# A change to a kernel

A Trainium2 kernel in raw Bass. Each change is traced through the code before it is run; then its result is given, and at the end why.

## The inputs

The reference program's inputs, by name, type and shape:

~~~text
x: float32 [64, 128, 256]
ctx_1024: float32 [64, 128, 256]
mask_BxS2_ik0: int32 [64, 128]
mask_BxS2_bk0: bool [64, 128]
L0_attn_in_proj_w: float32 [1312, 256]
L0_attn_conv_w: float32 [512, 1, 4]
L0_attn_conv_b: float32 [512]
L0_attn_A_log: float32 [32]
L0_attn_Dp: float32 [32]
L0_attn_dt_bias: float32 [32]
L0_attn_norm_w: float32 [512]
L0_attn_out_proj_w: float32 [256, 512]
L0_xattn_Wq: float32 [256, 256]
L0_xattn_bq: float32 [256]
L0_xattn_Wk: float32 [256, 256]
L0_xattn_bk: float32 [256]
L0_xattn_Wv: float32 [256, 256]
L0_xattn_bv: float32 [256]
L0_ffn_Wr: float32 [256, 16]
L0_ffn_Wg: float32 [16, 256, 128]
L0_ffn_Wu: float32 [16, 256, 128]
L0_ffn_Wd: float32 [16, 128, 256]
L0_ffn_Sg: float32 [256, 256]
L0_ffn_Su: float32 [256, 256]
L0_ffn_Sd: float32 [256, 256]
L1_attn_w_qkv: float32 [256, 768]
L1_attn_w_proj: float32 [256, 256]
L1_xattn_ln_x_w: float32 [256]
L1_xattn_ln_x_b: float32 [256]
L1_xattn_ln_l_w: float32 [256]
L1_xattn_ln_l_b: float32 [256]
L1_xattn_Wq: float32 [256, 512]
L1_xattn_Wkv: float32 [256, 1024]
L1_xattn_q_scale: float32 [64]
L1_xattn_k_scale: float32 [64]
L1_xattn_Wo: float32 [512, 256]
L1_xattn_ln_o_w: float32 [256]
L1_xattn_ln_o_b: float32 [256]
L1_ffn_weight: float32 [256, 256]
~~~

## The kernel

This version passes the check below. Parts that the changes do not touch are left out, as marked.

~~~python
from contextlib import ExitStack
import numpy as np
import concourse.bass as bass
from concourse import mybir
F32 = mybir.dt.float32
BF16 = mybir.dt.bfloat16
F16 = mybir.dt.float16
I32 = mybir.dt.int32
U32 = mybir.dt.uint32
U8 = mybir.dt.uint8
ACT = mybir.ActivationFunctionType
ALU = mybir.AluOpType
AX = mybir.AxisListType
NB, T, D = 64, 128, 256
P = 128
DC = D // P
DI, NH, HP, NS, NCONV = 512, 32, 16, 128, 4
IC = DI // P
AH, AW = 16, 16
NG = AH // 4
NE, FF, FS = 16, 128, 256
XH, XW = 8, 64
KV = XH * XW
LN_EPS, RMS_EPS, L2_EPS, Q_EPS = 1e-5, 1e-5, 1e-12, 1e-8
MASK0 = 10000.0
NEG = -1e30
BLOCKED = -30000.0
ROUND = 1.5 * 2.0 ** 23
ROOM = NB * T + P
TILES = 2 * NB + NE
SPARE = NE * ROOM
DEEP = 8
TERMS = 8
ORDER = {
    1: {
        "SP": """
            Yc Ncb0 Mx Ncb1 Ncb2 Ncb3 Gm Ox Xm Dco Go
        """,
        "POOL": """
# ... lines 40 to 50 stand in the diff
            YcT Pt0 Zz Yk Yv Zzh Pt1 Ggu Gguh Mln1n Pt2 Ddt Pt3 Ppv Gdn Ppv0 Ppv1 Ppv2 Ppv3 Vip1 POT Vip1h Wln2n Nv0 Wq Dcum Nv1 Nv2 Nv3 Bbc Xs0 Fln3n
            BCB Fr Oss Opr Xs2 Oprh VxsT Frk
        """,
    },
    3: {
        "SP": """
            Ax Cc Kx Lm Tx To
        """,
        "POOL": """
            Ag Kx4c Kln5 Aln4 Kln6 Clnc Tlno Tln7 Klq1 Lp0 Lp1 Lp2 Clq0 Lp3 Klq2
        """,
        "DVE": """
            Kln5 Clnc Ax3 Aln4 Kln5n Kln6 Aln4n Lmr Kln6n Tlno Clncn Tx5 Tln7 Lm0 Lm1 Taq Klq1 Ak Lm2 Lm3 Lp0 Lp1 Klu1 Am0 Am1 Am2 Am3 Lp2 Tx6 Clq0 Lp3 At0 Lt0
            At2 Klq2 Clu0 Lt2 Aho Klu2 Ax4
        """,
        "ACT": """
            Aln4n Kln6n Clncn Lp0 Lp1 Klq1 Aq TaT Lp2 Lp3 KlT1 Am0 Clq0 Am1 Am2 Am3 At1 Klq2 At3 Lt1 AOT Lt3 AoT ClT0 KlT2 Llo Cla3 Kla4
        """,
        "PE": """
            Two Twoh Aln4n Ls0 Kln6n Aq Clncn Kla0 Kla0h Aqv Ak Cla1 Ls2 TaT As0 Ttern KlT1 Cla1h Lt0 As3 Lt1 Kla2 At0 At1 Kla2h At2 At3 Apv Apv0 Apv1 Apv2 Apv3
            Lt2 Lt3 AOT Lpv0 AoT ClT0 KlT2 Apr Lpv1 Cla3 Cla3h Kla4 Kla4h
        """,
    },
}
def two_layers(nc, x_d, ctx_d, m0_d, m1_d, w_in, conv_w, conv_b, a_log, d_p, dt_bias, norm_w, w_out,
               wq0, bq0, wk0, bk0, wv0, bv0, w_r, w_g, w_u, w_d, s_g, s_u, s_d, w_qkv, w_proj,
               lnx_w, lnx_b, lnl_w, lnl_b, wq1, wkv1, q_sc, k_sc, wo1, lno_w, lno_b, w_tern, out_d):
    routed_d = nc.dram_tensor("routed_rows", (SPARE + P, D), F32)
# ... lines 79 to 83 left out
    with ExitStack() as ctx:
        def sb(name, shape, dt=F32):
            return ctx.enter_context(nc.sbuf_tensor(name, shape, dt))
        SEM, PER, BASE = {}, {}, {}
        def signals(chain, engine, names):
            sem = ctx.enter_context(nc.semaphore(f"{chain}_{engine}"))
# ... lines 90 to 100 left out
        def at(name, b, k=1):
            return b * PER[name] + k + BASE[name]
        def done(eng, name, b, k=1):
            eng.wait_ge(SEM[name], at(name, b, k))
        def was(eng, name, b, k=1):
            if not isinstance(b, int) or b > 0:
                eng.wait_ge(SEM[name], at(name, b, k) - PER[name])
        def tell(ins, name, by=1):
            ins.then_inc(SEM[name], by)
# ... lines 110 to 151 left out
        before = sb("before", [P, 2, P], BF16)
# ... lines 153 to 161 left out
        def part(n):
            at_, room[0] = room[0], room[0] + n
            assert room[0] <= 21760, room
# ... lines 165 to 167 left out
        xa, xn0, xTm, xn2, xT2, xnF, xTf = part(D), part(D), part(D), part(D), part(D), part(D), part(D)
# ... lines 169 to 171 left out
        bcT, dts = cut(part(2 * T), 2), cut(part(8 * NH), 8)
# ... lines 173 to 176 left out
        xr, x1, x1r, x2 = part(D), part(D), part(D), part(D)
        ctx0, ctxT = part(D), cut(part(D), DC)
        QT0, KT0, V0 = cut(part(512), NG), cut(part(D), DC), part(AH * (AW + 1)).rearrange("p (h w) -> p h w", h=AH)
        S0, PT0 = (part(2048).rearrange("p (j g k) -> p j g k", j=4, g=NG) for _ in range(2))
        thf, hg, hh, xo = part(FS), part(FS), part(FS), part(D)
# ... lines 182 to 185 left out
        QT1, KT1, V1 = cut(part(512), NG), cut(part(D), DC), part(AH * (AW + 1)).rearrange("p (h w) -> p h w", h=AH)
# ... lines 187 to 208 left out
        stM, stX, stF, stA, stC, stK, stT = (sb(f"st{c}", [P, 6]) for c in "MXFACKT")
        mvM, mvX, mvF, mvA, mvC, mvK, mvT = (sb(f"mv{c}", [P, 6]) for c in "MXFACKT")
        ss0 = sb("ss0", [P, 4])
        mx0 = sb("mx0", [P, AH])
        rc0 = sb("rc0", [P, AH])
        rt = sb("rt", [P, 10, NE])
        rti = sb("rti", [P, 2, 8], U32)
# ... lines 216 to 220 left out
        mx1 = sb("mx1", [P, AH])
        rc1 = sb("rc1", [P, AH])
# ... lines 223 to 249 left out
        signals("N", "PE", "Yk:4")
        signals("N", "POOL", "diff:4")
        signals("O", "DVE", "y2 ssv x1")
        signals("O", "PE", "ss mamba")
# ... lines 254 to 266 left out
        signals("P", "DVE", "x2")
# ... lines 268 to 273 left out
        signals("G", "DVE", "slot hh xo")
# ... lines 275 to 285 left out
        signals("C", "DVE", "lnc_var lnc_xn latss0 kn0")
        signals("C", "PE", "lnc_Tps la1 kT0 la3")
        signals("C", "ACT", "lnc_T latsq0 klT0 Vl0")
        signals("C", "POOL", "lnc_rstd latr0")
        signals("K", "DVE", "ln5_var ln5_xn ln6_var ln6_xn latss1 qn latss2 kn1")
        signals("K", "PE", "ln6_Tps la0 qT la2 kT1 la4")
        signals("K", "ACT", "ln6_T latsq1 qlT latsq2 klT1 Vl1")
        signals("K", "POOL", "x4c ln5_rstd ln6_rstd latr1 latr2")
        signals("L", "DVE", "mrow1 mxl:4 part:4 PTlv:2")
        signals("L", "PE", "Sl:4 PTlps:4 PVl")
        signals("L", "ACT", "Pl:4 PTls:2 olT")
        signals("L", "POOL", "Pln:4")
        signals("T", "DVE", "lno_var fo x5 ln7_var xf aq x6")
        signals("T", "PE", "wo aqTps tern")
        signals("T", "ACT", "aqT")
        signals("T", "POOL", "lno_rstd ln7_rstd")
        links = {"M_DVE": 1, "D_DVE": 13, "V_DVE": 2, "W_DVE": 1, "P_DVE": 2, "F_DVE": 4, "G_DVE": 5, "A_DVE": 5, "C_DVE": 1, "K_DVE": 2, "T_DVE": 7,
                 "M_POOL": 2, "W_POOL": 2, "F_POOL": 2, "A_POOL": 1, "C_POOL": 2, "K_POOL": 4, "T_POOL": 2}
        steps = {}
        for n, per in links.items():
            if per:
                sig(f"link_{n}", per)
                steps[n] = 0
        for n in ("passed_DVE", "passed_Pool", "w_first", "w_small", "w_later", "pads", "consts", "dve_setup", "act_setup", "pe_setup", "plan", "table", "turn",
                  "tails", "phase_PE", "phase_DVE", "phase_ACT", "phase_POOL"):
            sig(n, 0)
        def link(eng, name, b, ins, bare=False):
# ... lines 313 to 318 stand in the diff
        def weave(engine, phase, chains):
            come_to = {c: next(g, None) for c, g in chains.items()}
            for token in ORDER[phase][engine].split():
                c, step = token[0], token[1:]
                if c in come_to:
                    assert come_to[c] == step, (engine, phase, token, come_to)
                    come_to[c] = next(chains[c], None)
            assert not any(come_to.values()), (engine, phase, come_to)
            for n in steps:
                if n.endswith("_" + engine) and n[0] in chains:
                    assert steps[n] == links[n], (n, steps[n], links[n])
                    steps[n] = 0
        def program(eng, engine, phase, stages, between=None, apart=0):
            def body(n, first, last):
                weave(engine, phase, {c: chain(n - k if isinstance(n, int) else n + (-k)) for c, chain, k in stages if first <= k <= last})
            depth = 1 + max(k for _, _, k in stages)
            for n in range(depth):
                body(n, 0, n)
                if between:
                    between(n)
            for n in range(depth, apart):
                body(n, 0, depth - 1)
                between(n)
            with eng.Fori(max(depth, apart), NB) as i:
                body(i, 0, depth - 1)
            for n in range(NB, NB + depth - 1):
                body(n, n - NB + 1, depth - 1)
        def met(eng, me, k):
            eng.sem_inc(SEM[f"phase_{me}"], 1)
            for other in ("PE", "DVE", "ACT", "POOL"):
                if other != me:
                    eng.wait_ge(SEM[f"phase_{other}"], k)
        def entry(eng, what, tile, most):
            return nc.values_load_multi_w_load_instructions(table[0:1, what, bass.ds(tile, 1)], engines=[eng.engine], min_val=0, max_val=most)[1][0]
        def zeros_behind(eng, experts):
            ends = nc.values_load_multi_w_load_instructions(tail[0:1, experts[0]:experts[-1] + 1], engines=[eng.engine], min_val=0, max_val=SPARE - P)[1]
            for behind in ends:
                eng.dma_start(routed_d[bass.ds(behind, P), :], zero).then_inc(SEM["tails"], 16)
# ... lines 357 to 362 left out
        def _(sp):
            n_w = 0
            def load(dst, src, slow=False):
                nonlocal n_w
                sp.dma_start(dst, src, allow_slow_non_contiguous=slow).then_inc(SEM["w_first"], 16)
                n_w += 16
            def chunks(dst, src):
                load(dst[:, :, :], src.rearrange("(c p) n -> p c n", p=P))
            chunks(Win, w_in)
            chunks(Wout, w_out)
            for dst, src in ((Wq0, wq0), (Wk0, wk0), (Wv0, wv0), (Wr, w_r), (Wt, w_tern)):
                chunks(dst, src)
# ... lines 375 to 380 left out
            def M(b):
                yield "x"
                was(sp, "ln1_xn", b)
                tell(sp.dma_start(xa, rows(x_d, b)), "xa_in", 16)
# ... lines 385 to 388 left out
            def N(b):
                for j in range(4):
# ... lines 391 to 393 left out
                    was(sp, "Yk", b, j + 1)
                    heads8 = cum_d[bass.ds(b, 1), 8 * j:8 * j + 8, :].rearrange("a h t -> (a h t)")
                    tell(sp.dma_start(Ew[j], heads8.partition_broadcast(P)), f"wide{j}", 16)
            def O(b):
                yield "x"
                was(sp, "x1", b)
# ... lines 400 to 418 left out
            def later(n):
                def fetched(dst, src):
                    sp.dma_start(dst, src).then_inc(SEM["w_later"], 16)
# ... lines 422 to 425 left out
                if n < 8:
                    rows_, cols, src = slice(for_ * P, (for_ + 1) * P), slice(n % 2 * FF, (n % 2 + 1) * FF), (w_g, w_u)[n % 2]
                    fetched(Wgu[:, half_, for_, cols], src[half_, rows_, :].rearrange("e p f -> p e f"))
# ... lines 429 to 434 left out
                elif n < 19:
                    dst, src = ((Wp1, w_proj), (Wql, wq1), (Wkvl, wkv1), (Wol, wo1))[n - 15]
                    fetched(dst[:, :, :], src.rearrange("(c p) n -> p c n", p=P))
# ... lines 438 to 443 left out
            sp.wait_ge(SEM["xo_out"], at("xo_out", NB, 0))
            sp.wait_ge(SEM["meta_out"], at("meta_out", NB, 0))
            sp.wait_ge(SEM["scattered"], at("scattered", NB, 0))
# ... lines 447 to 460 left out
            sp.wait_ge(SEM["xo_out"], at("xo_out", NB, 0))
            sp.wait_ge(SEM["meta_out"], at("meta_out", NB, 0))
# ... lines 463 to 490 left out
            sp.wait_ge(SEM["out_done"], at("out_done", NB, 0))
        @block.gpsimd
        def _(pool):
# ... lines 494 to 530 left out
            def rstd(n, mv, b, c):
                done(pool, f"{n}_var", b)
                link(pool, c, b, g.tensor_tensor(mv[:, 2:3], mv[:, 1:2], eps[:, 0:1], ALU.add))
                tell(g.tensor_tensor(mv[:, 3:4], mv[:, 2:3], half_pow[:, 0:1], ALU.pow), f"{n}_rstd")
            def centre(n, mv, b, c):
                done(pool, f"{n}_var", b)
                link(pool, c, b, g.tensor_tensor(mv[:, 2:3], mv[:, 1:2], eps[:, 0:1], ALU.add))
                link(pool, c, b, g.tensor_tensor(mv[:, 3:4], mv[:, 2:3], half_pow[:, 0:1], ALU.pow), bare=True)
                tell(g.tensor_scalar(mv[:, 5:6], mv[:, 0:1], mv[:, 3:4], -1.0, ALU.mult, ALU.mult), f"{n}_rstd")
            def M(b):
                yield "ln1"
                centre("ln1", mvM, b, "M_POOL")
            def N(b):
                for n, j in enumerate((0, 1, 2, 3)):
# ... lines 545 to 548 left out
                    tell(g.tensor_tensor(E8[j], E8[j], cums[:, 8 * j:8 * j + 8].unsqueeze(2).broadcast_to([P, 8, T]), ALU.subtract), "diff")
# ... lines 550 to 559 left out
            def W(b):
                yield "ln2"
                centre("ln2", mvX, b, "W_POOL")
                yield "x1r"
                was(pool, "x2", b)
                tell(g.tensor_tensor(x1r, x1, bv0b[:, :], ALU.add), "x1r")
            def F(b):
                yield "ln3"
                centre("ln3", mvF, b, "F_POOL")
            def G(b):
                yield "sc"
                done(pool, "slot", b)
                pool.sem_inc(SEM["passed_Pool"], 1)
# ... lines 573 to 578 left out
            def group(j):
                for s in range(DEEP):
                    row = entry(pool, 1, j * DEEP + s, SPARE + (TILES - 1) * P)
                    pool.wait_ge(SEM["ye"], j * DEEP + (s + 1))
                    pool.sem_inc(SEM["passed_Pool"], 1)
# ... lines 584 to 591 left out
            def A(b):
# ... lines 593 to 595 left out
                pool.sem_inc(SEM["passed_Pool"], 1)
# ... lines 597 to 601 left out
            def unit(k, c, b):
                yield f"lq{k}"
                done(pool, f"latss{k}", b)
                link(pool, c, b, g.tensor_tensor(l2[:, k, :], l2[:, k, :], half_pow[:, :], ALU.pow), bare=True)
                tell(g.tensor_scalar(l2[:, k, :], l2[:, k, :], 1.0 / L2_EPS, None, ALU.min), f"latr{k}")
            def C(b):
                yield "lnc"
                rstd("lnc", mvC, b, "C_POOL")
                yield from unit(0, "C_POOL", b)
            def K(b):
# ... lines 612 to 619 left out
                yield from unit(1, "K_POOL", b)
                yield from unit(2, "K_POOL", b)
            def L(b):
                for n, k in enumerate(SCORED):
# ... lines 624 to 626 left out
                    tell(g.tensor_tensor(both, both, part_of[:, 2 * k:2 * k + 2].unsqueeze(2).broadcast_to([P, 2, 2 * T]), ALU.mult), "Pln")
            def T_(b):
                yield "lno"
                rstd("lno", mvT, b, "T_POOL")
                yield "ln7"
                rstd("ln7", mvT, b, "T_POOL")
            program(pool, "POOL", 3, (("A", A, 0), ("C", C, 1), ("K", K, 1), ("L", L, 2), ("T", T_, 3)))
        @block.vector
        def _(dve):
            v = nc.vector
            dve.wait_ge(SEM["w_first"], counts["w_first"])
            dve.wait_ge(SEM["w_small"], counts["w_small"])
            dve.wait_ge(SEM["consts"], 1)
            v.memset(zero, 0.0)
            for c in range(IC):
                v.tensor_scalar(Wout[:, c, :], Wout[:, c, :], normw[:, c:c + 1], None, ALU.mult)
            dve.wait_ge(SEM["act_setup"], 1)
            v.tensor_scalar(Aneg[:, :], Aneg[:, :], -1.0, None, ALU.mult)
            v.tensor_scalar(base[:, :], iota[:, :], float(ROOM), None, ALU.mult)
            for k in range(2):
                v.tensor_reduce(par[:, k:k + 1], ident[:, :].rearrange("p (a s w) -> p a s w", s=2, w=AW)[:, :, k, :], AX.XY, ALU.add)
            v.tensor_scalar(qks[:, 0:1], qks[:, 0:1], qks[:, 1:2], 8.0, ALU.mult, ALU.mult).then_inc(SEM["dve_setup"], 1)
            dve.wait_ge(SEM["dve_setup"], 1)
            for j in range(4):
                v.memset(mask_w[32 * j:32 * j + 1, :], MASK0)
            v.tensor_scalar(par[:, :], par[:, :], AW ** -0.5, None, ALU.mult).then_inc(SEM["dve_setup"], 1)
            dve.wait_ge(SEM["dve_setup"], 2)
            v.tensor_scalar(bq0s[:, :, 0], bqk0[:, 0, :], par[:, 0:1], None, ALU.mult)
# ... lines 655 to 661 stand in the diff
                tell(v.bn_aggr(mv[:, 0:2], st[:, :]), f"{n}_var")
                yield then
                done(dve, f"{n}_rstd", b)
                tell(v.scalar_tensor_tensor(dst, src, mv[:, 0:1], mv[:, 3:4].broadcast_to([P, D]), ALU.subtract, ALU.mult), f"{n}_xn")
            def scores(b, banks, S, mx, n, c):
                for j in range(4):
                    yield f"m{j}"
                    done(dve, f"S{n}", b, j + 1)
                    pj = banks[j][:, :].rearrange("p (g k) -> p g k", g=NG)
                    largest = v.tensor_reduce(mx[:, 4 * j:4 * j + 4], pj, AX.X, ALU.max, negate=True)
                    if j < 2:
                        link(dve, c, b, largest)
                        tell(v.tensor_tensor(S[:, j, :, :], pj, mx[:, 4 * j:4 * j + 4].unsqueeze(2).broadcast_to([P, NG, T]), ALU.add), f"S{n}max")
                    else:
                        tell(largest, f"S{n}max")
            def evac(b, banks, PT, n):
                for j in (0, 2):
                    yield f"t{j}"
                    done(dve, f"PT{n}ps", b, j + 1)
                    tell(v.tensor_copy(PT[:, j, :, :], banks[j][:, :].rearrange("p (g q) -> p g q", g=NG)), f"PT{n}v")
            def headout(b, bank, rc, o, c):
                pv = bank[:, :].rearrange("p (h w) -> p h w", w=32)
                link(dve, c, b, v.reciprocal(rc[:, :].unsqueeze(2), pv[:, :, AW:AW + 1]))
                return v.tensor_tensor(o.rearrange("p (h w) -> p h w", w=AW), pv[:, :, 0:AW],
                                       rc[:, :].unsqueeze(2).broadcast_to([P, AH, AW]), ALU.mult)
            across = lambda t: t.rearrange("p (h w) -> p h w", w=AW)
            pairs = lambda t: t.rearrange("p (i k w) -> p i k w", k=4, w=HP)[:, :, 0:4:3, :]
# ... lines 689 to 730 stand in the diff
                done(dve, "conv_th", b)
                tell(v.scalar_tensor_tensor(th0, th0, 1.0, xc, ALU.add, ALU.mult), "xs2")
                yield "xdt"
                done(dve, "xsT", b)
                done(dve, "a", b)
                was(dve, "Yk", b, 4)
                tell(v.tensor_tensor(pairs(xdt), Q[1][:, :].rearrange("p (i k w) -> p i k w", k=2, w=HP),
                                     dts[:, 6, :].rearrange("p (i k) -> p i k", k=2).unsqueeze(3).broadcast_to([P, NH // 2, 2, HP]), ALU.mult), "xdt")
            def B(b):
                yield "cb"
                done(dve, "CB", b)
                tell(v.tensor_tensor(Q[4][:, 3 * T:4 * T], Q[4][:, 2 * T:3 * T], triu[:, :], ALU.mult), "cbm")
            def Z(b):
                yield "gz"
                done(dve, "tz", b)
                was(dve, "yg", b)
                tell(v.scalar_tensor_tensor(gz, tz, 1.0, Q[1][:, :], ALU.add, ALU.mult), "gz")
            def N(b):
                for j in range(4):
                    yield f"m{j}"
                    done(dve, "E", b, j + 1)
                    done(dve, "cbm", b)
                    tell(v.tensor_tensor(E8[j], E8[j], Q[4][:, 3 * T:4 * T].unsqueeze(1).broadcast_to([P, 8, T]), ALU.mult), "M")
            def O(b):
                yield "y"
                done(dve, "Yk", b, 4)
                done(dve, "xs2", b)
                for c in range(IC):
                    o = slice(c * T, (c + 1) * T)
                    last = v.scalar_tensor_tensor(y2[:, o], th0[:, o], Dch[:, c:c + 1], Q[3][:, o], ALU.mult, ALU.add)
                tell(last, "y2")
                yield "ss"
                done(dve, "ss", b)
                tell(v.tensor_scalar(ss0[:, 1:2], Q[3][:, D:D + 1], 4.0 / DI, 16.0 * RMS_EPS, ALU.mult, ALU.add), "ssv")
                yield "x1"
                done(dve, "mamba", b)
                done(dve, "rms", b)
                done(dve, "xr_in", b, 16)
                was(dve, "x1r", b)
                was(dve, "ln2_xn", b)
                tell(v.scalar_tensor_tensor(x1, Q[3][:, 0:D], ss0[:, 2:3], xr, ALU.mult, ALU.add), "x1")
            def Y(b):
                yield "k"
                done(dve, "v0", b)
                was(dve, "S0", b, 4)
                tell(v.tensor_tensor(KT0, cut(Q[2][:, 0:D], DC), bqk0[:, 1, :].unsqueeze(2).broadcast_to([P, DC, T]), ALU.add), "k0c")
# ... lines 777 to 783 stand in the diff
                    yield f"m{j}"
                    done(dve, "S0", b, j + 1)
                    tell(v.tensor_reduce(mx0[:, 4 * j:4 * j + 4], banks[j][:, :].rearrange("p (g k) -> p g k", g=NG), AX.X, ALU.max, negate=True), "S0max")
            def P_(b):
# ... lines 788 to 795 stand in the diff
            cell = [0]
            def plane(n, rows_=NE):
                cell[0] += n
                return planned[0:rows_, cell[0] - n:cell[0]]
            step = [0]
            def then(ins):
                step[0] += 1
                ins.then_inc(SEM["table"], 1)
                dve.wait_ge(SEM["table"], step[0])
            count, tiles, lower, skip = plane(NE), plane(NE), plane(NE), plane(NE)
            row, row128, expert = plane(TILES, 1), plane(TILES, 1), plane(TILES, 1)
            def ends():
                then(v.tensor_copy(tail[:, :], base[0:1, :]))
                dve.sem_inc(SEM["plan"], 1)
                then(v.scalar_tensor_tensor(count, iota[0:NE, :], -float(ROOM), base[0:NE, :], ALU.mult, ALU.add))
                then(v.tensor_scalar(tiles, count, 127.0, 1.0 / P, ALU.add, ALU.mult))
                then(v.tensor_scalar(tiles, tiles, -63.5 / P, None, ALU.add))
                then(v.tensor_scalar(tiles, tiles, ROUND, ROUND, ALU.add, ALU.subtract))
                then(v.scalar_tensor_tensor(lower, before[0:NE, 0, 0:NE], -1.0, tiles, ALU.add, ALU.mult))
                then(v.tensor_reduce(upto[0:NE, 0:1], lower, AX.X, ALU.add, negate=True))
                then(v.tensor_scalar(over[0:NE, :], tile_no[:, :], upto[0:NE, 0:1], None, ALU.is_ge))
                then(v.tensor_scalar(skip, tiles, -float(P), float(ROOM), ALU.mult, ALU.add))
                then(v.tensor_tensor(skip, skip, ident[0:NE, 0:NE], ALU.mult))
                then(v.tensor_reduce(upto[0:NE, 1:2], skip, AX.X, ALU.add))
                dve.sem_inc(SEM["turn"], 1)
                then(v.tensor_scalar(row128, tile_no[0:1, :], float(P), None, ALU.mult))
            def tiles_of():
                dve.wait_ge(SEM["turn"], 2)
                then(v.tensor_tensor(row, Q[0][0:1, 0:TILES], row128, ALU.add))
                then(v.tensor_copy(table[:, 1, :], row))
                then(v.tensor_scalar(row, row, float(SPARE), None, ALU.min))
                then(v.tensor_copy(table[:, 0, :], row))
                then(v.tensor_scalar(expert, Q[0][0:1, TILES:2 * TILES], float(NE - 1), None, ALU.min))
# ... lines 829 to 861 stand in the diff
                    ends()
# ... lines 863 to 868 stand in the diff
                yield "xo"
                done(dve, "down", b)
                was(dve, "xo_out", b, 16)
                tell(v.tensor_tensor(xo, Q[7][:, D:2 * D], x2, ALU.add), "xo")
            program(dve, "DVE", 1, (("M", M, 0), ("D", D_, 0), ("B", B, 0), ("V", V, 0), ("Z", Z, 1), ("N", N, 1), ("O", O, 1), ("Y", Y, 2), ("W", W, 2), ("X", X, 2), ("P", P_, 3), ("F", F, 3), ("G", G, 4)))
            met(dve, "DVE", 1)
            def gate(t, s):
                done(dve, "eth", t)
                tell(v.scalar_tensor_tensor(ehg[s % 4], eth[s % 4], 1.0, Q[2 + s % 2][:, 0:FF], ALU.add, ALU.mult), "ehg")
                done(dve, "ehg", t)
                tell(v.scalar_tensor_tensor(ehh[s % 4], Q[2 + s % 2][:, FF:2 * FF], 0.5, ehg[s % 4], ALU.mult, ALU.mult), "ehh")
            def outcome(t, s):
                done(dve, "edown", t)
                if not isinstance(t, int):
                    dve.wait_ge(SEM[f"ye_out{s}"], t * 2 + (-2 * s))
                elif t >= DEEP:
                    dve.wait_ge(SEM[f"ye_out{s}"], 16 * (t // DEEP))
                tell(v.tensor_copy(ye[s], Q[6 + s % 2][:, 0:D]), "ye")
            def group(j):
                for s in range(DEEP):
                    gate(j * DEEP + s, s)
                    if not isinstance(j, int) or j > 0 or s >= 3:
                        outcome(j * DEEP + (s - 3), (s - 3) % DEEP)
            group(0)
            group(1)
            with dve.Fori(2, TILES // DEEP) as j:
                group(j)
# ... lines 896 to 901 left out
            v.reciprocal(wscale[:, 2:3], wscale[:, 1:2]).then_inc(SEM["dve_setup"], 1)
# ... lines 903 to 911 left out
            def A(b):
# ... lines 913 to 917 left out
                link(dve, "A_DVE", b, v.scalar_tensor_tensor(x3, y1, weights[:, 0:1], x2s, ALU.mult, ALU.add))
# ... lines 919 to 921 left out
                yield from norm("ln4", x3, xn4, stA, mvA, "A_DVE", b, "ln4n")
# ... lines 923 to 925 left out
                yield from scores(b, banks, S1, mx1, 1, "A_DVE")
                yield from evac(b, (Q[1], None, Q[0], None), PT1, 1)
# ... lines 928 to 940 left out
            def unit(k, n, dst, bank, b):
                yield f"lu{k}"
                done(dve, f"latr{k}", b)
                tell(v.tensor_tensor(lheads(dst), lheads(bank[:, :]), l2[:, k, :].unsqueeze(2).broadcast_to([P, XH, XW]), ALU.mult), n)
            def C(b):
                yield "lnc"
                done(dve, "ctx1_in", b, 16)
                yield from norm("lnc", ctx1, xnc, stC, mvC, "C_DVE", b, "lncn")
                yield from total(0, sqc, b)
                yield from unit(0, "kn0", kn[:, 0, :], Q[3], b)
            def K(b):
                yield "ln5"
                done(dve, "x4", b)
                yield from norm("ln5", x4, l5, stK, mvK, "K_DVE", b, "ln5n")
                yield "ln6"
                done(dve, "ln5_xn", b)
                yield from norm("ln6", l5, xn6, stK, mvK, "K_DVE", b, "ln6n")
                yield from total(1, sql, b)
                yield from unit(1, "qn", qn, Q[4], b)
                yield from total(2, sql, b)
                yield from unit(2, "kn1", kn[:, 1, :], Q[4], b)
            def L(b):
                yield "mr"
                done(dve, "mask1_in", b, 16)
                tell(v.tensor_scalar(mrow1[:, :, 0:T], mask1i[:, :].bitcast(U8).unsqueeze(1).broadcast_to([P, 2, T]), -NEG, NEG, ALU.mult, ALU.add), "mrow1")
# ... lines 966 to 969 left out
                for n, k in enumerate(SCORED):
# ... lines 971 to 973 left out
                    tell(v.reciprocal(part_of[:, 2 * k:2 * k + 2], den[:, 2 * k:2 * k + 2]), "part")
# ... lines 975 to 978 left out
            def T_(b):
                J = lambda ins, bare=False: link(dve, "T_DVE", b, ins, bare)
                yield "lno"
                done(dve, "wo", b)
                J(v.bn_stats(stT[:, :], Q[7][:, 0:D]), bare=True)
# ... lines 984 to 993 left out
                J(v.bn_stats(stT[:, :], x5), bare=True)
# ... lines 995 to 999 left out
                J(v.tensor_reduce(am[:, 0:1], xf, AX.X, ALU.max, apply_absolute_value=True))
                J(v.tensor_scalar(am[:, 0:1], am[:, 0:1], Q_EPS, None, ALU.add))
                J(v.reciprocal(am[:, 1:2], am[:, 0:1]))
                J(v.tensor_scalar(xf, xf, am[:, 1:2], 127.0, ALU.mult, ALU.mult))
                J(v.tensor_scalar(xf, xf, 127.0, -128.0, ALU.min, ALU.max))
# ... lines 1005 to 1012 left out
        def _(act):
            s_ = nc.scalar
            def load(dst, src, slow=False):
                act.dma_start(dst, src, allow_slow_non_contiguous=slow).then_inc(SEM["w_small"], 16)
# ... lines 1017 to 1019 left out
            for dst, src, c in ((convb, conv_b, IC), (normw, norm_w, IC)):
                load(dst[:, :], src.rearrange("(c p) -> p c", p=P), slow=True)
            for dst, src in ((Aneg, a_log), (dtb, dt_bias)):
                load(dst[:, :], src.partition_broadcast(P))
# ... lines 1024 to 1031 left out
            for k, src in enumerate((bq0, bk0)):
                load(bqk0[:, k, :], src.rearrange("(c p) -> p c", p=P), slow=True)
            load(bv0b[:, :], bv0.partition_broadcast(P))
            assert counts["loaded"] == counts["w_small"]
# ... lines 1036 to 1044 left out
                    for c in range(DC):
                        last = s_.activation(dst[:, c, :], pt[:, c, :], ACT.Identity, bias=wb[:, 1, c:c + 1], scale=wb[:, 0, c:c + 1])
                    tell(last, f"{n}_T")
            def normal(n, src, dst, mv, b):
                done(act, f"{n}_rstd", b)
                tell(s_.activation(dst, src, ACT.Identity, bias=mv[:, 5:6], scale=mv[:, 3:4]), f"{n}_xn")
            def softmax(b, banks, S, mx, n):
                for j in range(4):
                    yield f"m{j}"
                    done(act, f"S{n}max", b, j + 1)
                    if j < 2:
                        last = s_.activation(S[:, j, :, :], S[:, j, :, :], ACT.Exp)
                    else:
                        for g in range(NG):
                            last = s_.activation(S[:, j, g, :], banks[j][:, g * T:(g + 1) * T], ACT.Exp, bias=mx[:, 4 * j + g:4 * j + g + 1])
                    tell(last, f"P{n}")
            def evac(b, banks, PT, n, js=(1, 3)):
                for j in js:
                    yield f"t{j}"
                    done(act, f"PT{n}ps", b, j + 1)
                    tell(s_.activation(PT[:, j, :, :], cut(banks[j][:, :], NG), ACT.Copy), f"PT{n}s")
            def M(b):
                yield "ln1"
                normal("ln1", xa, xn0, mvM, b)
                yield "ln1n"
                was(act, "z", b)
                copyT("ln1", Q[0], xTm, b)
            def D_(b):
# ... lines 1073 to 1078 stand in the diff
                done(act, "cumps", b)
                was(act, "cum_out", b, 16)
                was(act, "diff", b, 4)
                tell(s_.activation(cums, Q[0][:, 2 * T + NH:2 * T + 2 * NH], ACT.Copy), "cums")
                tell(s_.activation(cumT[0:NH, :], Q[0][0:NH, 3 * T:4 * T], ACT.Copy), "cumT")
            def B(b):
                yield "bc"
                done(act, "bc", b)
                tell(s_.activation(bcT, cut(Q[4][:, 0:2 * T], 2), ACT.Copy), "bcT")
            def V(b):
                yield "cv"
                done(act, "ip1", b)
                was(act, "xs2", b)
                for c in range(IC):
                    last = s_.activation(xc[:, c * T:(c + 1) * T], Q[1][:, c * T:(c + 1) * T], ACT.Identity, bias=convb[:, c:c + 1], scale=convw[:, c, NCONV - 1:])
                tell(last, "conv0")
                yield "cth"
                done(act, "conv", b)
                was(act, "y2", b)
                tell(s_.activation(th0, xc, ACT.Tanh, scale=0.5), "conv_th")
            def Z(b):
                yield "tz"
                done(act, "z", b)
                tell(s_.activation(tz, Q[1][:, :], ACT.Tanh, scale=0.5), "tz")
            def N(b):
                yield "e0"
                done(act, "diff", b, 1)
                tell(s_.activation(Ew[0], Ew[0], ACT.Abs), "gap")
# ... lines 1107 to 1127 left out
            def Y(b):
# ... lines 1129 to 1134 left out
                tell(s_.activation(V0[:, :, 0:AW], Q[2][:, D:2 * D].rearrange("p (h w) -> p h w", w=AW), ACT.Copy), "v0c")
            def W(b):
                yield "ln2"
                normal("ln2", x1, xn2, mvX, b)
                yield "ln2n"
                copyT("ln2", Q[2], xT2, b)
# ... lines 1141 to 1143 left out
                src = cut(Q[2][:, D:2 * D], DC)
                dst = QT0.rearrange("p (c k) q -> p c k q", k=2)
                for k in range(2):
                    for c in range(DC):
                        last = s_.activation(dst[:, c, k, :], src[:, c, :], ACT.Identity, bias=bq0s[:, c, k:k + 1], scale=par[:, k:k + 1])
# ... lines 1149 to 1161 left out
            def P_(b):
                yield from evac(b, (Q[5], Q[6], Q[5], Q[6]), PT0, 0, range(4))
# ... lines 1164 to 1166 left out
            def F(b):
                yield "ln3"
                was(act, "scattered", b, 32)
                normal("ln3", x2, xnF, mvF, b)
                yield "ln3n"
                copyT("ln3", Q[7], xTf, b)
# ... lines 1173 to 1209 left out
            def A(b):
# ... lines 1211 to 1215 left out
                src = cut(Q[1][:, 0:D], DC)
                dst = QT1.rearrange("p (c k) q -> p c k q", k=2)
                for k in range(2):
                    last = s_.activation(dst[:, :, k, :], src, ACT.Copy, scale=par[:, k:k + 1])
                tell(last, "q1c")
                tell(s_.activation(V1[:, :, 0:AW], Q[1][:, D:2 * D].rearrange("p (h w) -> p h w", w=AW), ACT.Copy), "v1c")
                yield from softmax(b, banks, S1, mx1, 1)
                yield from evac(b, (None, Q[2], None, Q[1]), PT1, 1)
# ... lines 1224 to 1286 left out
        def _(pe):
# ... lines 1288 to 1300 left out
            def transposes(out, src, n):
                for c in range(n):
                    last = nc.tensor.transpose(out[:, c * P:(c + 1) * P], src[:, c * P:(c + 1) * P], ident[:, :])
# ... lines 1304 to 1307 left out
            def lnT(n, src, bank, b, idle=0):
                awake(bank[:, 0:D], idle)
                done(pe, f"{n}_xn", b)
                tell(transposes(bank, src, DC), f"{n}_Tps")
            def across_heads(bank, W, src):
                for k in range(DC):
                    last = dot(bank[:, k * T:(k + 1) * T], lambda c: W[:, c, k * P:(k + 1) * P], lambda c: src[:, c, :])
# ... lines 1315 to 1327 left out
            def values(b, bank, PT, V, n, by="vsvs"):
                for j in range(4):
                    yield f"pv{j}"
                    done(pe, f"PT{n}{by[j]}", b, by[:j + 1].count(by[j]))
                    for g in range(NG):
                        h = 8 * (g // 2) + 2 * j + g % 2
                        last = mm(bank[32 * (h % 4):32 * (h % 4) + AW + 1, h // 4 * T:(h // 4 + 1) * T], V[:, h, :], PT[:, j, g, :], start=True, stop=True)
                tell(last, f"PV{n}")
            def M(b):
                yield "ln1n"
                was(pe, "cumT", b)
                lnT("ln1", xn0, Q[0], b)
            def D_(b):
# ... lines 1341 to 1346 left out
                mm(Q[0][:, 2 * T + NH:2 * T + 2 * NH], triu[:, :], dts[:, 7, :], start=True, stop=True)
                tell(mm(Q[0][0:NH, 3 * T:4 * T], dts[:, 7, :], triu[:, :], start=True, stop=True), "cumps")
# ... lines 1349 to 1379 left out
            def N(b):
                for j in range(4):
                    yield f"v{j}"
                    if j == 0:
                        done(pe, "xdt", b)
                        was(pe, "x1", b)
# ... lines 1386 to 1391 left out
                    tell(last, "Yk")
            def O(b):
                yield "ss"
                done(pe, "sq", b)
                tell(dot(Q[3][:, D:D + 1], lambda c: sq0[:, c * T:(c + 1) * T], lambda c: ones[:, 0:1], IC), "ss")
# ... lines 1397 to 1399 left out
                last = yield from halves("pr", Q[3][:, 0:D], lambda c: yg[:, c * T:(c + 1) * T], lambda c: Wout[:, c, :], IC)
# ... lines 1401 to 1411 left out
            def W(b):
# ... lines 1413 to 1415 left out
                lnT("ln2", xn2, Q[2], b)
# ... lines 1417 to 1419 left out
            def X(b):
                banks = (Q[5], Q[6], Q[5], Q[6])
                def mask(banks, js):
                    for j in js:
                        r = slice(32 * j, 32 * j + 32)
                        mm(banks[j][:, :].rearrange("p (g k) -> p g k", g=NG), mask_w[r, :], mrow[r, :].unsqueeze(1).broadcast_to([32, NG, T]), start=True, stop=False)
                yield "s0"
                was(pe, "x2", b)
# ... lines 1428 to 1434 left out
            def P_(b):
# ... lines 1436 to 1443 left out
                yield "pv"
                done(pe, "PT0s", b, 3)
                done(pe, "v0c", b)
                yield from values(b, Q[5], PT0, V0, 0, "ssss")
# ... lines 1448 to 1450 left out
            def F(b):
                yield "ln3n"
                was(pe, "xo", b)
                lnT("ln3", xnF, Q[7], b)
# ... lines 1455 to 1462 left out
            def G(b):
# ... lines 1464 to 1475 left out
                done(pe, "hh", b)
                tell(dot(Q[7][:, D:2 * D], lambda c: hh[:, c * P:(c + 1) * P], lambda c: Wsd[:, c, :]), "down")
# ... lines 1478 to 1530 left out
            def A(b):
                banks = (Q[0], Q[1], Q[2], Q[0])
                def mask(banks, js):
                    for i in range(4):
                        k = slice(32 * i, 32 * i + 32)
                        for j in js:
                            r = slice(32 * j, 32 * j + 32)
                            mm(banks[j][:, :].rearrange("p (g k) -> p g k", g=NG)[:, :, k], causal[r, i, :],
                               eye32[r, :].unsqueeze(1).broadcast_to([32, NG, 32]), start=i == 0, stop=False)
# ... lines 1540 to 1550 left out
                yield "s0"
# ... lines 1552 to 1564 left out
                yield "pv"
                done(pe, "PT1s", b)
                yield from values(b, Q[2], PT1, V1, 1)
# ... lines 1568 to 1576 left out
            def C(b):
# ... lines 1578 to 1583 left out
                last = yield from halves("la1", Q[3][:, :], con, lambda c: Wkvl[:, c, 0:KV])
# ... lines 1585 to 1590 left out
                last = yield from halves("la3", Q[3][:, :], con, lambda c: Wkvl[:, c, KV:2 * KV])
                tell(last, "la3")
            def K(b):
# ... lines 1594 to 1599 left out
                last = yield from halves("la0", Q[4][:, :], lat, lambda c: Wql[:, c, :])
# ... lines 1601 to 1606 left out
                last = yield from halves("la2", Q[4][:, :], lat, lambda c: Wkvl[:, c, 0:KV])
# ... lines 1608 to 1613 left out
                last = yield from halves("la4", Q[4][:, :], lat, lambda c: Wkvl[:, c, KV:2 * KV])
                tell(last, "la4")
            def L(b):
# ... lines 1617 to 1627 left out
                yield "s0"
# ... lines 1629 to 1643 left out
                for u in range(2):
                    yield f"pv{u}"
# ... lines 1646 to 1659 left out
            def T_(b):
                yield "wo"
                done(pe, "olT", b)
                last = yield from halves("wo", Q[7][:, 0:D], lambda c: olT[:, c, :], lambda c: Wol[:, c, :], IC)
# ... lines 1664 to 1681 left out
def kernel(**inputs):
    import numpy as _np
    import concourse.bacc as _bacc
    from concourse import mybir as _mybir
    from concourse.bass_utils import run_bass_kernel_spmd as _run
# ... lines 1687 to 1701 left out
~~~

## The check

Each version is built for the chip and then run in the instruction-level simulator with its race detector on. The run must end, and the outputs must be finite and agree with the reference within bounds. A version can fail by a data race, a semaphore race, a deadlock, NaN or inf, wrong values, a read of memory that it has not written, or a refusal by the build. The simulator fills memory that was never written with NaN and refuses most reads of bytes that still belong to an earlier tile.

## Change 1, to the kernel above

~~~diff
--- before.py
+++ after.py
@@ -40,11 +40,11 @@
             Nd0 Nd1 Mln1 Nd2 Nd3 Wln2 Gsc Fln3 Osq Oyg Wx1r Orms
         """,
         "DVE": """
-            Mln1 Wln2 Gtop Gslot Nm0 Zgz Yk Ghg Ddt Nm1 Dsp Dsp6 Dsp4 Dsp2 Gxo Dsp0 Pho Nm2 Fln3 Nm3 Vcv1 Oy Vcv2 Xm0 Xm1 Oss Vcv3 Fr Vxs2 Xm2 Xm3
+            Mln1 Mln1v Wln2 Wln2v Gtop Gwt Gslot Gsb Gsn Nm0 Zgz Yk Ghg Ghh Ddt Nm1 Dsp Dsr Dss Dsz Ds7 Ds6 Ds5 Ds4 Ds3 Ds2 Ds1 Gxo Ds0 Dsd Dsa Pho Phm Phx Nm2 Fln3 Fln3v Nm3 Vcv1 Oy Vcv2 Xm0 Xm1 Oss Vcv3 Fr Fri Frs Frb Vxs2 Xm2 Xm3
             Vxdt Bcb Ox1
         """,
         "ACT": """
-            YcT Ne0 Pt0 Nf0 Ne1 Ztz Mln1 Nf1 Gth Mln1n Pt1 Pt2 Dab Ne2 Pt3 Wln2 Xmr POT Yv Nf2 Ne3 Wln2n Nf3 Vcv Dcum Wq Bbc Fln3 Fln3n Xm0 Xm1 Vcth
+            YcT Ne0 Pt0 Nf0 Ne1 Ztz Mln1 Nf1 Gth Mln1n Pt1 Pt2 Dab Dae Ne2 Pt3 Wln2 Xmr POT Yv Nf2 Ne3 Wln2n Nf3 Vcv Dcum Wq Bbc Fln3 Fln3n Xm0 Xm1 Vcth
             Frx Xm2 Xm3
         """,
         "PE": """
@@ -313,6 +313,14 @@
             steps[name] += 1
             assert steps[name] <= links[name], name
             ins.then_inc(SEM[f"link_{name}"], 1)
+            eng.wait_ge(SEM[f"link_{name}"], at(f"link_{name}", b, steps[name]))
+            if bare:
+                eng.sem_inc(SEM[f"passed_{eng.engine.name}"], 1)
+        def cue(name, ins):
+            steps[name] += 1
+            assert steps[name] <= links[name], name
+            ins.then_inc(SEM[f"link_{name}"], 1)
+        def heed(eng, name, b, bare=False):
             eng.wait_ge(SEM[f"link_{name}"], at(f"link_{name}", b, steps[name]))
             if bare:
                 eng.sem_inc(SEM[f"passed_{eng.engine.name}"], 1)
@@ -655,7 +663,9 @@
             v.tensor_scalar(bq0s[:, :, 1], bqk0[:, 0, :], par[:, 1:2], None, ALU.mult).then_inc(SEM["dve_setup"], 1)
             dve.wait_ge(SEM["dve_setup"], 3)
             def moments(n, src, st, mv, c, b):
-                link(dve, c, b, v.bn_stats(st[:, :], src), bare=True)
+                cue(c, v.bn_stats(st[:, :], src))
+                yield f"{n}v"
+                heed(dve, c, b, bare=True)
                 tell(v.bn_aggr(mv[:, 0:2], st[:, :]), f"{n}_var")
             def norm(n, src, dst, st, mv, c, b, then):
                 link(dve, c, b, v.bn_stats(st[:, :], src), bare=True)
@@ -689,42 +699,55 @@
             def M(b):
                 yield "ln1"
                 done(dve, "xa_in", b, 16)
-                moments("ln1", xa, stM, mvM, "M_DVE", b)
+                yield from moments("ln1", xa, stM, mvM, "M_DVE", b)
             def D_(b):
-                J = lambda ins, bare=False: link(dve, "D_DVE", b, ins, bare)
+                J = lambda ins: cue("D_DVE", ins)
                 yield "dt"
                 done(dve, "dt", b)
                 tell(v.tensor_tensor(dts[:, 0, :], Q[0][:, 2 * T:2 * T + NH], dtb[:, :], ALU.add), "dt_pre")
                 yield "sp"
                 done(dve, "dt_exp", b)
-                u = dts[:, 1, :]
+                u, s, z, tail_of = (dts[:, k, :] for k in range(1, 5))
                 J(v.scalar_tensor_tensor(dts[:, 5, :], u, 2.0, u, ALU.add, ALU.max))
+                yield "sr"
+                heed(dve, "D_DVE", b)
                 J(v.reciprocal(dts[:, 5, :], dts[:, 5, :]))
-                s, z, tail_of = dts[:, 2, :], dts[:, 3, :], dts[:, 4, :]
+                yield "ss"
+                heed(dve, "D_DVE", b)
                 J(v.tensor_tensor(s, u, dts[:, 5, :], ALU.mult))
+                yield "sz"
+                heed(dve, "D_DVE", b)
                 J(v.tensor_tensor(z, s, s, ALU.mult))
+                yield f"s{TERMS - 1}"
+                heed(dve, "D_DVE", b)
                 J(v.tensor_scalar(tail_of, z, 2.0 / (2 * TERMS - 1), None, ALU.mult))
                 for k in range(TERMS - 2, 0, -1):
-                    if k % 2 == 0:
-                        yield f"sp{k}"
+                    yield f"s{k}"
+                    heed(dve, "D_DVE", b)
                     J(v.scalar_tensor_tensor(tail_of, tail_of, 2.0 / (2 * k + 1), z, ALU.add, ALU.mult))
-                yield "sp0"
+                yield "s0"
+                heed(dve, "D_DVE", b)
+                J(v.scalar_tensor_tensor(tail_of, tail_of, 2.0, s, ALU.add, ALU.mult))
+                yield "sd"
+                heed(dve, "D_DVE", b)
                 was(dve, "xdt", b)
-                J(v.scalar_tensor_tensor(tail_of, tail_of, 2.0, s, ALU.add, ALU.mult))
                 J(v.scalar_tensor_tensor(dts[:, 6, :], dts[:, 0, :], 0.0, tail_of, ALU.max, ALU.add))
+                yield "sa"
+                heed(dve, "D_DVE", b)
                 tell(v.tensor_tensor(dts[:, 7, :], dts[:, 6, :], Aneg[:, :], ALU.mult), "a")
             def V(b):
-                J = lambda ins, bare=False: link(dve, "V_DVE", b, ins, bare)
                 for shift in range(1, NCONV):
                     yield f"cv{shift}"
                     if shift == 1:
                         done(dve, "conv0", b)
+                    else:
+                        heed(dve, "V_DVE", b)
                     for c in range(IC):
                         late = xc[:, c * T + shift:(c + 1) * T]
                         k = NCONV - 1 - shift
                         last = v.scalar_tensor_tensor(late, Q[1][:, c * T:(c + 1) * T - shift], convw[:, c, k:k + 1], late, ALU.mult, ALU.add)
                     if shift < NCONV - 1:
-                        J(last)
+                        cue("V_DVE", last)
                     else:
                         tell(last, "conv")
                 yield "xs2"
@@ -777,7 +800,7 @@
             def W(b):
                 yield "ln2"
                 done(dve, "x1", b)
-                moments("ln2", x1, stX, mvX, "W_DVE", b)
+                yield from moments("ln2", x1, stX, mvX, "W_DVE", b)
             def X(b):
                 banks = (Q[5], Q[6], Q[5], Q[6])
                 for j in range(4):
@@ -788,8 +811,12 @@
                 yield "ho"
                 done(dve, "PV0", b, 2)
                 pv = Q[6][:, :].rearrange("p (h w) -> p h w", w=32)
-                link(dve, "P_DVE", b, v.reciprocal(rc0[:, :].unsqueeze(2), pv[:, :, AW:AW + 1]))
-                link(dve, "P_DVE", b, v.tensor_tensor(pv[:, :, 0:AW], pv[:, :, 0:AW], rc0[:, :].unsqueeze(2).broadcast_to([P, AH, AW]), ALU.mult))
+                cue("P_DVE", v.reciprocal(rc0[:, :].unsqueeze(2), pv[:, :, AW:AW + 1]))
+                yield "hm"
+                heed(dve, "P_DVE", b)
+                cue("P_DVE", v.tensor_tensor(pv[:, :, 0:AW], pv[:, :, 0:AW], rc0[:, :].unsqueeze(2).broadcast_to([P, AH, AW]), ALU.mult))
+                yield "hx"
+                heed(dve, "P_DVE", b)
                 done(dve, "x1r", b)
                 was(dve, "xo", b)
                 tell(v.tensor_tensor(across(x2), pv[:, :, 0:AW], across(x1r), ALU.add), "x2")
@@ -829,33 +856,44 @@
                 then(v.tensor_copy(table[:, 2, :], expert))
                 dve.sem_inc(SEM["plan"], 1)
             def F(b):
-                J = lambda ins, bare=False: link(dve, "F_DVE", b, ins, bare)
                 yield "ln3"
                 done(dve, "x2", b)
-                moments("ln3", x2, stF, mvF, "F_DVE", b)
+                yield from moments("ln3", x2, stF, mvF, "F_DVE", b)
                 yield "r"
                 done(dve, "rout", b)
                 dve.sem_inc(SEM["passed_DVE"], 1)
                 logits, top = Q[7][:, D:D + NE], rt[:, 3, 0:8]
-                J(v.max(top, logits), bare=True)
-                J(v.max_index(rti[:, 0, :], top, logits))
+                cue("F_DVE", v.max(top, logits))
+                yield "ri"
+                heed(dve, "F_DVE", b, bare=True)
+                cue("F_DVE", v.max_index(rti[:, 0, :], top, logits))
+                yield "rs"
+                heed(dve, "F_DVE", b)
                 tell(v.tensor_scalar(rt[:, 0, 0:1], top[:, 0:1], -1.0, None, ALU.mult), "rmax")
                 for k in range(2):
                     last = v.scalar_tensor_tensor(sel[:, k, :], iota[:, :], rti[:, 0, k:k + 1], ones[:, 0:NE], ALU.is_equal, ALU.mult)
-                J(last)
+                cue("F_DVE", last)
+                yield "rb"
+                heed(dve, "F_DVE", b)
                 tell(v.tensor_tensor(selb[:, :], sel[:, 0, :], sel[:, 1, :], ALU.add), "sel")
             def G(b):
-                J = lambda ins, bare=False: link(dve, "G_DVE", b, ins, bare)
+                J = lambda ins: cue("G_DVE", ins)
                 yield "top"
                 done(dve, "rexp", b)
                 was(dve, "meta_out", b, 16)
                 J(v.reciprocal(rt[:, 0, 2:3], rt[:, 0, 1:2]))
+                yield "wt"
+                heed(dve, "G_DVE", b)
                 v.tensor_scalar(meta[:, 2:4].bitcast(F32), rt[:, 2, 0:2], rt[:, 0, 2:3], None, ALU.mult)
                 yield "slot"
                 done(dve, "rank", b)
                 J(v.tensor_tensor(rt[:, 7, :], Q[7][:, D:D + NE], base[:, :], ALU.add))
+                yield "sb"
+                heed(dve, "G_DVE", b)
                 J(v.tensor_tensor(base[:, :], Q[7][:, D + NE:D + 2 * NE], base[:, :], ALU.add))
                 J(v.tensor_tensor(rt[:, 8:10, :], sel[:, :, :], rt[:, 7, :].unsqueeze(1).broadcast_to([P, 2, NE]), ALU.mult))
+                yield "sn"
+                heed(dve, "G_DVE", b)
                 with nc.allow_low_precision(reason="one whole number below 2**24 and zeros"):
                     tell(v.tensor_reduce(meta[:, 0:2], rt[:, 8:10, :], AX.X, ALU.add), "slot")
                 if isinstance(b, int) and b == NB - 1:
@@ -863,6 +901,8 @@
                 yield "hg"
                 done(dve, "gth", b)
                 J(v.scalar_tensor_tensor(hg, thf, 1.0, Q[7][:, 0:FS], ALU.add, ALU.mult))
+                yield "hh"
+                heed(dve, "G_DVE", b)
                 tell(v.scalar_tensor_tensor(hh, Q[7][:, FS:2 * FS], 0.5, hg, ALU.mult, ALU.mult), "hh")
                 if isinstance(b, int) and b == NB - 1:
                     tiles_of()
@@ -1073,6 +1113,7 @@
                 yield "ab"
                 done(act, "dt_pre", b)
                 tell(s_.activation(dts[:, 1, :], dts[:, 0, :], ACT.Abs), "dt_abs")
+                yield "ae"
                 done(act, "dt_abs", b)
                 tell(s_.activation(dts[:, 1, :], dts[:, 1, :], ACT.Exp, scale=-1.0), "dt_exp")
                 yield "cum"
~~~

### Trace

1. Hunks in order.
- ORDER phase 1: DVE gains Mln1v, Wln2v, Fln3v, Gwt, Gsb, Gsn, Ghh, Dsr, Dss, Dsz, Ds7 to Ds0, Dsd, Dsa, Phm, Phx, Fri, Frs, Frb and loses Dsp6 to Dsp0; ACT gains Dae.
- `link` keeps its body. `cue` (increment only) and `heed` (wait, optional `passed` increment) are new.
- `moments` becomes a generator that yields `{n}v`; it touches stM, stX, stF, mv and the links M, W, F.
- M, D_ and V: `yield from`, D_ split into single operations on dts rows 1 to 7, `was(dve, "xdt", b)` moved by one operation, V's link wait moved to the next shift (xc).
- W: `yield from`. P_: split into three (rc0, Q[6], x2).
- F: split (rt row 3, rti, sel, selb). G: split (rt, meta, base, hg, hh), with one wait fewer.
- ACT D_: a yield "ae" between the two activations on dts row 1.

2. Do tokens and yields agree? `weave` asserts `come_to[c] == step`.
- D_ yields dt, sp, sr, ss, sz, then `f"s{TERMS - 1}"` = s7, then k = 6 down to 1 gives s6 to s1, then s0, sd, sa. The string lists Ddt, Dsp, Dsr, Dss, Dsz, Ds7, Ds6 to Ds1, Ds0, Dsd, Dsa in that order.
- G yields top, wt, slot, sb, sn, hg, hh, xo; the tokens are the same eight.
- F yields ln3, ln3v, r, ri, rs, rb. P_ yields ho, hm, hx. V yields cv1, cv2, cv3, xs2, xdt. M and W give ln1, ln1v and ln2, ln2v.
- ACT D_ gives ab, ae, cum, and the tokens are Dab, Dae, Dcum.
All lists match, so the first assertion holds, and `not any(come_to.values())` holds with it.

3. Do the step counts reach `links`? The assertion is `steps[n] == links[n]`.
- D_: sp 1, sr 2, ss 3, sz 4, s7 5, s6 to s1 6 to 11, s0 12, sd 13; `"D_DVE": 13`.
- V: cv1 and cv2 cue, since `shift < NCONV - 1` is true for 1 and 2; 2 of 2.
- G: reciprocal 1, rt row 7 2, base 3, rt rows 8 and 9 4, hg 5; 5 of 5.
- F: bn_stats 1, max 2, max_index 3, sel 4; 4 of 4. P_ 2, M 1, W 1.
Counts agree. `heed` does not raise the count, and each link name is used by one chain letter only, so interleaving chains cannot shift a `steps[name]` between a cue and its heed.

4. Is any caller of `moments` left calling it without `yield from`? That would emit nothing and leave mv unwritten. The printed callers are M, W and F, all changed. A, C and K use `norm`, which still uses `link`, and T uses `bn_stats` directly. Signals ln1_var, ln2_var and ln3_var are therefore still told, after the heed.

5. Wait values. `heed` waits for `at(f"link_{name}", b, steps[name])`, the very formula in `link`. For V, b = 0: cv2 waits for offset 1, cv3 for offset 2; for b = 63, 126 + 1 and 126 + 2. All increments of one link come from DVE, which the Trainium skill (TensorE page) calls strict FIFO. An increment of block b + 1 is issued after block b's last heed, so no later increment can stand in for an earlier one.

6. Which instructions really change place? The old DVE string has `Nm1 Dsp Dsp6 Dsp4 Dsp2 Gxo Dsp0 Pho`; the new one has the same sequence with the D pieces adjacent, and Gxo still lies between the k = 1 operation and the s0 operation. Everywhere else the added tokens follow their parents directly: Mln1 Mln1v, Wln2 Wln2v, Gtop Gwt Gslot Gsb Gsn, Ghg Ghh, Pho Phm Phx, Fln3 Fln3v, Fr Fri Frs Frb. So compute instructions keep their order. What moves is a wait in three places: over Gxo, over Oy, and over Xm0 Xm1 Oss; and G loses one wait.

7. Could Gxo run into the unfinished k = 1 write of tail_of? xo reads `Q[7][:, D:2 * D]` and x2 and writes xo. dts row 4 is not among these. `yield "s0"` then does `heed` before reading tail_of, so the read after write is covered.

8. Could Oy run into the unfinished cv1? cv1 writes xc and reads Q[1] and convw. Oy reads th0, Dch and Q[3] and writes y2, after `done(dve, "Yk", b, 4)` and `done(dve, "xs2", b)`. None is xc. cv2 reads xc only after `heed(dve, "V_DVE", b)`, and DVE page warnings about same-engine reads are met by that semaphore wait.

9. Could cv2's pending write meet Xm0, Xm1 or Oss? Those read Q[5], Q[6] and `Q[3][:, D:D + 1]`, and write mx0 and ss0. cv2 touches xc and Q[1]. Bank sharing between engines is no different: PE reuse of Q[1] waits on signals told after "conv" or later DVE operations, and FIFO puts cv2 before them. cv3 heeds step 2 before rereading xc, and "conv" is told by cv3's last operation, after all of them.

10. Does the moved `was(dve, "xdt", b)` leave a write uncovered? Previously it stood before the s0 operation, which writes tail_of (row 4). The earlier block's xdt reads `dts[:, 6, :]`. Row 6 is written in "sd", after the `was`. Row 4's only readers are D_'s own chain, the last being the row 6 operation, heeded at "sa" of the earlier block. The wait still precedes the one write that needs it. It waits for a DVE operation issued earlier, so it cannot hang.

11. Are the renamed D_ operands right? `u, s, z, tail_of = (dts[:, k, :] for k in range(1, 5))` gives rows 1, 2, 3, 4, as the old lines did. `dt_exp` writes row 1 before "sp". Row 5 is written at sp, inverted at sr after a heed, read at ss after a heed; row 2 is read at sz after a heed; row 3 at s7 after one. The series multipliers are untouched.

12. G's missing wait: `J(base ...)` is followed at once by `J(rt[:, 8:10, :] ...)`. The second reads sel and rt row 7 and writes rt 8 to 9; base is not involved. Row 7 was heeded at "sb", which also closes the old read of base before base is overwritten. At "sn" the wait is for offset 4, hence both completions. `ends()` reads base after that heed, and so does the next block's row 7 operation. Two pending increments of one semaphore by one FIFO engine are both required by a wait for 4, so no ambiguous wait arises.

13. G's weight: the reciprocal is heeded at "wt" before `rt[:, 0, 2:3]` is used. hg is heeded at "hh" before hh is computed. P_: rc0 heeded before the multiply, Q[6] heeded before x2; `x1r` and `xo` waits still precede the x2 write. F: top heeded, with the `bare` increment still between wait and max_index; rti heeded before sel, sel before selb.

14. ACT: Dab and Dae are adjacent, and `done(act, "dt_abs", b)` still precedes the Exp on row 1. No instruction moves. No new operand, buffer or dtype appears anywhere, so legality and space do not change.

15. Weighing: the change splits waits from their instructions while keeping the instruction order, and counts and tokens agree. The riskiest new access is Oy, and then Xm0, issued with a V write of xc pending; `heed(dve, "V_DVE", b)` at cv2 and cv3 closes it, as the intervening operations touch other memory. The forecast is a pass, with residual doubt only for left-out lines.

Verdict before the run: it passes the check (chance of passing: 95 in 100).

### Result

The version passed the check.

## Why change 1 passed

A near version failed with a data race:

~~~text
PsumBankConflict: PSUM bank conflict (core 0): Activation READ(Q7) and the earlier DVE READ(Q7) both use PSUM bank 7, partitions 0-31, and nothing orders them: the earlier instruction is DVE instruction #194 and engine Activation is only synchronized with DVE instructions through #193.
Prior Instruction I-2753 : DVE MaxIndex out=[dt.uint32@rti_set:[[16, 128], [1, 8]]] in=[dt.float32@rt_set+48:[[160, 128], [1, 8]], dt.float32@Q7_set+256:[[512, 128], [1, 16]]]  update:S[link_F_DVE]++1
[cut]
~~~

From that version to this one:

~~~diff
--- before.py
+++ after.py
@@ -867,8 +867,8 @@
                 yield "ri"
                 heed(dve, "F_DVE", b, bare=True)
-                tell(v.tensor_scalar(rt[:, 0, 0:1], top[:, 0:1], -1.0, None, ALU.mult), "rmax")
                 cue("F_DVE", v.max_index(rti[:, 0, :], top, logits))
                 yield "rs"
                 heed(dve, "F_DVE", b)
+                tell(v.tensor_scalar(rt[:, 0, 0:1], top[:, 0:1], -1.0, None, ALU.mult), "rmax")
                 for k in range(2):
                     last = v.scalar_tensor_tensor(sel[:, k, :], iota[:, :], rti[:, 0, k:k + 1], ones[:, 0:NE], ALU.is_equal, ALU.mult)
~~~

The place that the near version broke is the router step in F. `rmax` is the signal that the message implies ACT waits for before it reads Q7, though the ACT lines that do so are left out. `max_index` also reads `logits`, which is `Q[7][:, D:D + NE]`.

In the passing version the order is `cue("F_DVE", v.max_index(...))`, `yield "rs"`, `heed(dve, "F_DVE", b)`, and only then the `tell(..., "rmax")`. The heed waits for the increment that `max_index` itself makes, so a waiter on `rmax` is behind that read of Q7. The earlier `v.max` is covered by the heed at "ri".

The near version told `rmax` before `max_index` was issued. Its run reports Activation READ(Q7) against the DVE MaxIndex READ(Q7), bank 7, partitions 0-31. MaxIndex is DVE instruction #194, and Activation is synchronized with DVE only through #193, which is likely the `rmax` operation. Moving that `tell` below the heed is the whole difference. The kernel before the change had the same protection: `J(v.max_index(...))` waited inside `link` before `rmax`.

The deciding rule is in the message and in the Trainium skill's PSUM page: two engines on one bank and quadrant must be ordered, reads against reads included. That page has such pairs raising PSUM_COLLISION on trn2. The near version on a chip is not run.

The trace in hindsight. The forecast was right, but the deciding place was hardly traced. Step 13 closes F's data dependencies ("top heeded", "rti heeded before sel, sel before selb") and never asks which engine `rmax` releases onto Q7 while `max_index` still reads it. Step 15 names Oy as the riskiest access; the near run points to F.

Step 6 is false in "What moves is a wait in three places": `was(dve, "xdt", b)` also moves past the s0 operation, so four move, as step 10 itself shows.

Step 9's claim that PE reuse of Q[1] waits on later signals rests on left-out lines. The counts in steps 2, 3 and 5 recount correctly. The pass settles, for the simulator, the doubt over left-out lines in step 15.

To carry over. When a fused wait is split into an increment and a later wait, check each signal told near the split: every PSUM read of the bank and quadrant that the signal releases to another engine must be issued before the signalling compute instruction on that engine, be that instruction, or be ordered before or behind the other engine's access in another way, for example by a wait.
